# A change to a kernel

A Trainium2 kernel in raw Bass. Each change is traced through the code before it is run; then its result is given, and at the end why.

## The inputs

From the reference program:

~~~python
kernel_name = 'mk_vit_tower_d1_tok_img768_r4_baa32f'
~~~

The reference program's inputs, by name, type and shape:

~~~text
x: float32 [128, 3, 64, 64]
L0_tok_W: float32 [192, 768]
L0_tok_b: float32 [192]
L0_attn_W_attn: float32 [192, 576]
L0_attn_b_attn: float32 [576]
L0_attn_W_proj: float32 [192, 192]
L0_attn_b_proj: float32 [192]
L0_ffn_norm_scale: float32 [192]
L0_ffn_gate_w: float32 [16, 192]
L0_ffn_gate_b: float32 [16]
L0_ffn_mlp1_w: float32 [16, 768, 192]
L0_ffn_mlp1_b: float32 [16, 768]
L0_ffn_mlp2_w: float32 [16, 192, 384]
L0_ffn_mlp2_b: float32 [16, 192]
~~~

## The kernel

This version passes the check below. Parts that the changes do not touch are left out, as marked.

~~~python
import math
from contextlib import ExitStack
import numpy as np
import concourse.bass as bass
from concourse import mybir
ALU = mybir.AluOpType
ACT = mybir.ActivationFunctionType
AX_X = mybir.AxisListType.X
F32 = mybir.dt.float32
BF16 = mybir.dt.bfloat16
I32 = mybir.dt.int32
U32 = mybir.dt.uint32
P = 128
TOKENS = 2048
TILES = TOKENS // P
SEQ = 16
IMGS = P // SEQ
DIM = 192
HALF = DIM // 2
PATCH = 768
PCH = PATCH // P
HEADS, HD = 12, 16
HH = HEADS // 2
EXPERTS, TOPK = 16, 4
INNER = 384
ICH = INNER // P
# ... lines 27 to 33 left out
ROW = 212
W_AT, ID_AT = DIM, DIM + EXPERTS
EARLY, EARLY_TILES = 4, 10
FINAL = SLOTS - EARLY
TABLE_STEPS, EARLY_STEPS, EARLY_SOON = 29, 18, 8
GROUP = 32
PAIRS = P // GROUP
YCH = HEADS // (P // GROUP)
V_N = DIM + HD
STAGES = 7
PACKETS = 4
# ... lines 45 to 47 left out
EARLY_PAIRS = EARLY // 2
R_PAIRS = (SLOTS + 1) // 2
REST, LIN = INNER, 2 * INNER
LOADS_E = 7
# ... lines 52 to 96 left out
def build(nc, x, consts, w_tok, b_tok, w_qkv, b_qkv, w_proj, nscale, w_gate, b_gate,
          w1, b1, w2, b2, out):
    routed = nc.dram_tensor("routed_rows", (SPARE + P, ROW), F32, kind="Internal").ap()
    with ExitStack() as ctx:
        def sb(name, shape, dt=F32):
            return ctx.enter_context(nc.sbuf_tensor(name, shape, dt))
# ... lines 103 to 106 left out
        banks = [bank(f"bank{i}") for i in range(8)]
# ... lines 108 to 111 left out
        ident = const("ident")
# ... lines 113 to 119 left out
        b1_sb = sb("b1_sb", [2 * ICH * EXPERTS, P])
# ... lines 121 to 135 left out
        qk = sb("qk", [P, 2 * DIM])
        qT = sb("qT", [HALF, 2, P])
        k_spread_all = sb("k_spread", [P, 2, IMGS, HH * SEQ])
        k_spread = k_spread_all[0:HALF].rearrange("p c i (h k) -> p c (i h k)", h=HH).rearrange(
# ... lines 140 to 146 left out
        yT = sb("yT", [P, YCH, P])
# ... lines 148 to 151 left out
        packet = [sb(f"packet{i}", [P, ROW]) for i in range(PACKETS)]
        tT = sb("tT", [HALF + 1, 2, P])
        top_v, top_i = sb("top_v", [P, 8]), sb("top_i", [P, 8], U32)
        top_d, top_e, top_w = sb("top_d", [P, TOPK]), sb("top_e", [P, TOPK]), sb("top_w", [P, TOPK])
        esum, einv = sb("esum", [P, 1]), sb("einv", [P, 1])
        onehot = sb("onehot", [P, TOPK, EXPERTS])
        onehot_w = sb("onehot_w", [P, TOPK, EXPERTS])
        onehot_r = sb("onehot_r", [P, TOPK, EXPERTS])
        combT = sb("combT", [EXPERTS, P])
# ... lines 161 to 167 stand in the diff
        passed = sb("passed", [P, EXPERTS])
        of_tile = sb("of_tile", [P, 11])
        ends_at = sb("ends_at", [P, EXPERTS])
# ... lines 171 to 174 left out
        pad_to = sb("pad_to", [P, SLOTS], I32)
        table_i = sb("table_i", [1, 4, SLOTS], I32)
        ones_f = sb("ones_f", [P, EXPERTS])
        full_i, full_i2 = sb("full_i", [P, EXPERTS], I32), sb("full_i2", [P, EXPERTS], I32)
        full, fend, fjump = sb("full", [P, EXPERTS]), sb("fend", [P, EXPERTS]), sb("fjump", [P, EXPERTS])
        fpassed, fends_at, fjumped = (sb(n, [P, EXPERTS]) for n in ("fpassed", "fends_at", "fjumped"))
        of_early = sb("of_early", [P, 8])
# ... lines 182 to 188 left out
        rows += [a[:, 0:ROW] for a in (rope_c, rope_s, qk)]
# ... lines 190 to 193 left out
        row_to = sb("row_to", [P, NY], I32)
        gate_act = [k_spread_all[:, b].rearrange("p i a -> p (i a)")[:, 0:INNER] for b in range(2)]
        lin = [v_sb[:, b, 0:INNER] for b in range(2)]
        act_sb = [p_spread[:, ICH * b:ICH * (b + 1), :] for b in range(4)]
# ... lines 198 to 200 left out
        ps_e, ps_b = banks[0][:, 0:DIM], banks[0][:, 256:256 + DIM]
        ps_qk = banks[1][:, 0:2 * DIM]
        def turned(b, a, rows=HALF):
            return banks[b][0:rows, a:a + 2 * P].rearrange("p (c t) -> p c t", c=2)
        ps_yT = banks[2][:, 0:YCH * P].rearrange("p (c t) -> p c t", c=YCH)
        ps_r, ps_cnt = banks[2][:, 384:384 + EXPERTS], banks[2][:, 416:416 + EXPERTS]
        ps_qT, ps_g = turned(3, 0), banks[3][:, 256:256 + EXPERTS]
        ps_kT = turned(4, 0)
        ps_v, ps_p = banks[5][:, 0:DIM], banks[5][:, 256:256 + DIM]
# ... lines 210 to 216 stand in the diff
        ps_rT, ps_rT_early = [turned(4, 0, P), turned(5, 0, P)], [turned(4, 0, P), turned(4, 256, P)]
        ps_yo = [banks[6][:, 0:DIM], banks[7][:, 0:DIM]]
        consts_in, wtok_in, wqkv_in, wsmall_in = sem("consts_in"), sem("wtok_in"), sem("wqkv_in"), sem("wsmall_in")
        x_in = [sem("x_in0"), sem("x_in1")]
        experts_in, base_out, dump_out = sem("experts_in"), sem("base_out"), sem("dump_out")
        b1_turned = sem("b1_turned")
        setup_pool, setup_dve, setup_act = sem("setup_pool"), sem("setup_dve"), sem("setup_act")
        names = ("embedded h0_ready stats1_ready mv1_ready ve1_ready rstd1_ready xn_ready xn_turned xnT_ready "
                 "qk_done v_done rope_c_ready rope_s_ready qk_ready v_ready q_turned k_turned qT_ready k_spread_ready scores_done "
                 "half_s_ready sc1_ready rmax_ready sc2_ready prob_ready rsum_ready rinv_done rinv_ready p_pair_ready pT_ready "
                 "p_spread_ready pv_done yT_ready proj_done h1_ready stats2_ready mv2_ready "
                 "ve2_ready roots_ready base_ready gain_ready shift_ready normed_ready t_row_ready t_turned "
                 "tT_ready gated top_v_ready top_i_ready top_d_ready top_e_ready einv_ready top_w_ready "
                 "onehot_ready onehot_w_ready comb_ready token_ready chosen_ready ranked comb_turned "
                 "combT_ready b2_done base_full place_ready onehot_r_ready row_i_ready "
                 "chosen_before_ready").split()
        s = {n: sem(n) for n in names}
        scattered = [sem(f"scattered{i}") for i in range(PACKETS)]
        early_counted, early_step, early_turned, early_ready = (
            sem(n) for n in ("early_counted", "early_step", "early_turned", "early_ready"))
# ... lines 237 to 243 left out
        def wait(eng, semaphore, count):
            if not (isinstance(count, int) and count <= 0):
                eng.wait_ge(semaphore, count)
        def rows_out(t, buf):
            return (t - buf) * 16 * TOPK // PACKETS
# ... lines 249 to 251 left out
            for n in range(tiles + stages - 1):
                step(lambda k: n - k if 0 <= n - k < tiles else None,
                     lambda k, back=0: min(max(n - back - k + 1, 0), tiles), n)
# ... lines 255 to 261 stand in the diff
            def written_out(n):
                step(lambda k: n - k if 0 <= n - k < tiles else None,
                     lambda k, back=0: min(max(n - back - k + 1, 0), tiles), n)
            for n in range(begin, first):
                written_out(n)
            with eng.Fori(first, last - unroll + 1, unroll) as n0:
                for u in range(unroll):
                    step(lambda k: n0 + (u - k), lambda k, back=0: n0 + (u - k + 1 - back), u)
            for n in range(last, tiles + stages - 1):
# ... lines 271 to 275 left out
        def slots_of(pair, n):
            if pair is None:
# ... lines 278 to 282 left out
        def _(sp):
# ... lines 284 to 287 left out
            sp.dma_start(wqkv_sb[0:HALF], w_qkv).then_inc(wqkv_in, 16)
            sp.dma_start(wqkv_sb[HALF:HALF + 1, 1, :], b_qkv).then_inc(wqkv_in, 16)
            sp.dma_start(wproj_sb[:], w_proj).then_inc(wsmall_in, 16)
            sp.dma_start(nscale_bc[:], nscale.to_broadcast([P, DIM])).then_inc(wsmall_in, 16)
            sp.dma_start(wgate_sb[0:HALF], w_gate).then_inc(wsmall_in, 16)
            sp.dma_start(wgate_sb[HALF:HALF + 1, 1, :], b_gate).then_inc(wsmall_in, 16)
            sp.dma_start(b2_sb[:], b2).then_inc(wsmall_in, 16)
            sp.dma_start(b1_sb[:], b1[0].rearrange("e (c p) -> (e c) p", p=P)).then_inc(wsmall_in, 16)
# ... lines 296 to 299 left out
            def load_expert(e):
                one = bass.ds(e, 1)
                half, third = P // 2, P - HALF
                for to, col, c, at, rows_n, a, n in (
# ... lines 304 to 306 left out
                    sp.dma_start(w1_sb[to:to + rows_n, one, col:col + n], w1[at:at + rows_n, c, one, a:a + n]
                                 ).then_inc(experts_in, 16)
                sp.dma_start(w2_sb[:, bass.ds(e, 1)], w2[:, bass.ds(e, 1)]).then_inc(experts_in, 16)
            def store_base(t):
                wait(sp, s["base_full"], t + 1)
# ... lines 312 to 335 left out
            sp.wait_ge(early_ready, 1)
            sp.wait_ge(s["embedded"], TILES)
            for buf in range(PACKETS):
                sp.wait_ge(scattered[buf], 16 * TOPK * ((EARLY_TILES + PACKETS - 1 - buf) // PACKETS))
# ... lines 340 to 346 left out
            for buf in range(PACKETS):
                sp.wait_ge(scattered[buf], 16 * TOPK * TILES // PACKETS)
# ... lines 349 to 360 left out
        def _(pe):
            mm, turn = nc.tensor.matmul, nc.tensor.transpose
            def bank_free(*owed):
                for name, count in owed:
                    wait(pe, s[name], count)
            def embed(t, buf, loads):
                pe.wait_ge(x_in[buf], loads)
                for c in range(PCH):
                    last = mm(ps_e, x_sb[buf][:, c, :], wtok_sb[:, c, :], start=(c == 0), stop=(c == PCH - 1))
                last.then_inc(s["embedded"], 1)
            def turn_halves(t, dst, src, ready, done):
                pe.wait_ge(s[ready], t + 1)
                for c in range(2):
                    last = turn(dst[:, c, :], src[:, c * HALF:(c + 1) * HALF], ident)
                last.then_inc(s[done], 1)
            def rank(t):
                pe.wait_ge(s["chosen_ready"], t + 1)
                pe.wait_ge(s["chosen_before_ready"], t + 1)
                to = ranks_of(t)
                mm(to, before_bf[:], chosen[:], start=True, stop=False)
                mm(to, ones_bf[:], chosen_before[:], start=False, stop=True).then_inc(s["ranked"], 1)
                if t == EARLY_TILES:
# ... lines 383 to 389 stand in the diff
                mm(ps_qk, xnT[:, 1, :], wqkv_sb[:, 1, 0:2 * DIM], start=False, stop=True).then_inc(s["qk_done"], 1)
            def v_product(t):
                mm(ps_v, xnT[0:HALF, 0, :], wqkv_sb[0:HALF, 0, 2 * DIM:], start=True, stop=False)
                mm(ps_v, xnT[:, 1, :], wqkv_sb[:, 1, 2 * DIM:], start=False, stop=True).then_inc(s["v_done"], 1)
            def scores(t):
                pe.wait_ge(s["qT_ready"], t + 1)
                pe.wait_ge(s["k_spread_ready"], t + 1)
                n = HH * GROUP
                for c in range(2):
                    for j in range(PAIRS):
                        a = j * GROUP
                        last = mm(ps_s[a:a + GROUP, c * n:(c + 1) * n], qT[:, c, a:a + GROUP],
                                  k_spread[:, c, j].rearrange("p h i k -> p (h i k)"), start=True, stop=True)
                last.then_inc(s["scores_done"], 1)
            def project(t):
                pe.wait_ge(s["yT_ready"], t + 1)
                for c in range(YCH):
                    last = mm(ps_p, yT[:, c, :], wproj_sb[:, c, :], start=(c == 0), stop=(c == YCH - 1))
                last.then_inc(s["proj_done"], 1)
            def gate(t):
                pe.wait_ge(s["tT_ready"], t + 1)
                mm(ps_g, tT[0:HALF, 0, :], wgate_sb[0:HALF, 0, :], start=True, stop=False)
                mm(ps_g, tT[:, 1, :], wgate_sb[:, 1, :], start=False, stop=True).then_inc(s["gated"], 1)
            def experts_bias(t):
                pe.wait_ge(s["combT_ready"], t + 1)
                mm(bias_of(t), combT[:], b2_sb[:], start=True, stop=True).then_inc(s["b2_done"], 1)
            def values(t, buf):
                pe.wait_ge(s["p_spread_ready"], t + 1)
                for h in range(HEADS):
                    g, c = h % (P // GROUP), h // (P // GROUP)
                    last = mm(ps_yT[g * GROUP:(g + 1) * GROUP, c, :], v_sb[:, buf, h * HD:(h + 2) * HD],
                              p_spread[:, h, :], start=True, stop=True)
                last.then_inc(s["pv_done"], 1)
            def turn_rows(j, buf, count):
                pe.wait_ge(rows_in[buf], count)
                wait(pe, r["rT_ready"], j - 1)
                for c in range(2):
                    a = c * (DIM - P)
                    last = turn(ps_rT[buf % 2][:, c, :], rows[buf][:, a:a + P], ident)
                last.then_inc(r["rows_turned"], 1)
            def first_whole(j, buf, start):
# ... lines 431 to 435 left out
                for part, dst in enumerate((ps_glu[buf % 2], ps_lin[buf % 2])):
                    for c in range(ICH):
                        a = part * LIN + c * P
                        last = mm(dst[:, c * P:(c + 1) * P], w[:, a:a + P], t[:, part, :],
                                  start=(start and c == 0), stop=(not start and c == ICH - 1))
                return last
            def first_rest(j, buf, start):
# ... lines 443 to 448 left out
                for c in range(ICH):
                    for part, dst in enumerate(parts):
                        k = half * (1 - part)
                        last = mm(dst[:, c * P:(c + 1) * P], w[k:k + half, REST + c * P:REST + (c + 1) * P],
# ... lines 453 to 463 left out
            def second_layer(j, buf, expert):
                pe.wait_ge(r["act_ready"], j + 1)
                wait(pe, r["y_out_ready"], j - 1)
                for c in range(ICH):
                    last = mm(ps_yo[buf % 2], act_sb[buf % 4][:, c, :],
                              w2_sb[:, bass.ds(expert, 1), c, :].rearrange("p a f -> p (a f)"),
                              start=(c == 0), stop=(c == ICH - 1))
                last.then_inc(r["experts_done"], 1)
            def expert_of(j):
                return pe.value_load(table_i[0:1, 0, bass.ds(j, 1)], min_val=0, max_val=EXPERTS - 1)
            def turn_early(pair):
                for j in (2 * pair, 2 * pair + 1):
                    pe.wait_ge(rows_in[j], 16)
                    wait(pe, r["rT_ready"], 2 * pair)
                    for c in range(2):
                        a = c * (DIM - P)
                        last = turn(ps_rT_early[j % 2][:, c, :], rows[j][:, a:a + P], ident)
                    last.then_inc(r["rows_turned"], 1)
            def second_early(pair):
                experts = [expert_of(j) for j in (2 * pair, 2 * pair + 1)]
                for j, expert in zip((2 * pair, 2 * pair + 1), experts):
                    if j == 1:
                        pe.wait_ge(table_ready, 1)
# ... lines 487 to 493 stand in the diff
                    turn_halves(tile(1), ps_xT, xn, "xn_ready", "xn_turned")
                if tile(2) is not None:
                    bank_free(("qT_ready", seen(2, 1)), ("top_i_ready", seen(5, 1)))
                    turn_halves(tile(2), ps_qT, qk[:, 0:DIM], "qk_ready", "q_turned")
                    bank_free(("k_spread_ready", seen(2, 1)))
                    turn_halves(tile(2), ps_kT, qk[:, DIM:2 * DIM], "qk_ready", "k_turned")
# ... lines 500 to 506 stand in the diff
                    qk_product(tile(1))
                if tile(6) is not None:
                    bank_free(("place_ready", seen(6, 1)), ("yT_ready", seen(3, 1)))
                    if tile(6) >= TILES - 2:
                        bank_free(("h1_ready", TILES))
                    rank(tile(6))
                    if tile(6) == TILES - 1:
                        mm(ps_cnt_late, ones_bf[:], chosen[:], start=True, stop=False)
# ... lines 515 to 532 stand in the diff
                    embed(t, par, 16 * (t // 2 + 1) if isinstance(t, int) else (t - par) * 8 + 16)
                if isinstance(tile(0), int) and tile(0) == 0:
                    pe.wait_ge(consts_in, 16)
                    pe.wait_ge(wqkv_in, 32)
# ... lines 537 to 539 left out
                    pe.wait_ge(setup_dve, 3)
                if tile(5) is not None:
                    bank_free(("top_i_ready", seen(5, 1)), ("qT_ready", seen(2)))
                    gate(tile(5))
                if tile(2) is not None:
                    bank_free(("sc1_ready", seen(2, 1)), ("combT_ready", seen(6)))
                    scores(tile(2))
                if tile(6) is not None:
                    bank_free(("base_full", seen(6, 1)), ("h0_ready", seen(0)))
                    if tile(6) >= TILES - 3:
                        bank_free(("tT_ready", seen(5)))
                    if tile(6) == TILES - 1:
                        first_end(0, 0)
                        bank_free(("top_i_ready", TILES))
                        first_layer(1, 1, False)
                    experts_bias(tile(6))
                if tile(1) is not None:
                    bank_free(("v_ready", seen(1, 1)), ("h1_ready", seen(4)))
# ... lines 558 to 571 stand in the diff
            unrolled(STAGES, TILES, step)
            turn_early(1)
            first_layer(2, 2, True)
            pe.wait_ge(s["combT_ready"], TILES)
            pe.wait_ge(table_step, TABLE_STEPS)
            for i, a in enumerate((0, 1, 2, 10)):
                mm(ps_tab[:, i * FINAL:(i + 1) * FINAL], of_tile[0:FINAL, a:a + 1], ident[0:FINAL, 0:FINAL],
                   start=True, stop=True)
            mm(ps_valid, of_tile[0:FINAL, 3:4].to_broadcast([FINAL, P]), ident[0:FINAL, 0:FINAL],
               start=True, stop=True).then_inc(table_turned, 1)
            first_layer(3, 3, False)
            pe.wait_ge(s["base_full"], TILES)
# ... lines 584 to 586 left out
            for j in (EARLY, EARLY + 1):
                turn_rows(j, j, 16)
            def r_step(pair, seen, n):
                for i, (j, buf) in enumerate(slots_of(pair(1), n - 1)):
                    first_layer(j, buf, i == 0)
                if isinstance(pair(2), int) and pair(2) < EARLY_PAIRS:
                    experts = []
                else:
                    experts = [expert_of(j) for j, buf in slots_of(pair(2), n - 2)]
# ... lines 596 to 601 left out
        def _(act):
            def copy(dst, src):
                return nc.scalar.activation(dst, src, ACT.Copy)
            for tile_T in (xnT, tT):
                act.wait_ge(setup_pool, 1)
                copy(tile_T[HALF:HALF + 1, 1, :], ones_bf[HALF:HALF + 1, :]).then_inc(setup_act, 1)
            def move(t, dst, src, done, free, ready):
                act.wait_ge(s[done], t + 1)
                wait(act, s[free], t)
                copy(dst, src).then_inc(s[ready], 1)
            def spread_keys(t):
                act.wait_ge(s["k_turned"], t + 1)
                wait(act, s["scores_done"], t)
                for h in range(HH):
                    last = nc.scalar.activation(
                        k_spread[:, :, :, h], ps_kT.rearrange("p c (j i k) -> p c j i k", j=PAIRS, i=2),
                        ACT.Copy, scale=const("head", HALF)[:, h:h + 1])
                last.then_inc(s["k_spread_ready"], 1)
            def spread_probs(t):
                act.wait_ge(s["pT_ready"], t + 1)
                wait(act, s["pv_done"], t)
                for j in range(PAIRS):
                    a = j * GROUP
                    last = copy(p_spread[a:a + GROUP, :, a:a + GROUP], pT[a:a + GROUP])
                last.then_inc(s["p_spread_ready"], 1)
            def gate(j, buf):
                b = buf % 2
                act.wait_ge(r["first_done"], j + 1)
                wait(act, r["act_ready"], j - 1)
                for c in range(ICH):
                    a = c * P
                    last = nc.scalar.activation(gate_act[b][:, a:a + P], ps_glu[b][:, a:a + P], ACT.Silu,
                                                bias=w1_now[b][:, GLU_B + c:GLU_B + c + 1], scale=ALPHA)
                last.then_inc(r["gate_ready"], 1)
            def copy_w1(j, buf, expert):
                wait(act, r["first_done"], j - 1)
                wait(act, r["gate_ready"], j - 1)
                wait(act, r["lin_ready"], j - 1)
                copy(w1_now[buf % 2][:], w1_sb[:, bass.ds(expert, 1), :].rearrange("p a f -> p (a f)")
                     ).then_inc(r["w1_ready"], 1)
# ... lines 642 to 644 left out
            def note_weight(j, buf, expert):
                wait(act, r["y_out_ready"], j - NX + 1)
                nc.scalar.activation(row_w[:, buf:buf + 1], rows[buf][:, bass.ds(expert + W_AT, 1)], ACT.Copy,
                                     scale=1.0 / ALPHA).then_inc(r["noted"], 1)
            def experts_early(pair):
                return [act.value_load(table_i[0:1, 0, bass.ds(j, 1)], min_val=0, max_val=EXPERTS - 1)
                        for j in (2 * pair, 2 * pair + 1)]
            def turned_early(pair):
                for j in (2 * pair, 2 * pair + 1):
                    act.wait_ge(r["rows_turned"], 2 * pair + 2)
                    copy(rT[j % 2][:], ps_rT_early[j % 2]).then_inc(r["rT_ready"], 1)
            def step(tile, seen, n):
                if tile(3) is not None:
# ... lines 658 to 662 left out
                if tile(1) is not None:
                    move(tile(1), xnT[0:HALF], ps_xT, "xn_turned", "v_done", "xnT_ready")
                if tile(2) is not None:
                    move(tile(2), qT[:], ps_qT, "q_turned", "scores_done", "qT_ready")
                    t = tile(2)
# ... lines 668 to 692 stand in the diff
                    act.wait_ge(s["gain_ready"], t + 1)
                    wait(act, s["t_row_ready"], t)
                    nc.scalar.activation(normed[:], h1[:], ACT.Identity, bias=shift[:, 0:1], scale=roots[:, 0:1]
                                         ).then_inc(s["normed_ready"], 1)
                    nc.scalar.activation(h0[:, t, :], h1[:], ACT.Identity, bias=shift[:, 1:2], scale=gain[:]
                                         ).then_inc(s["base_ready"], 1)
                if tile(5) is not None:
                    t = tile(5)
# ... lines 701 to 708 stand in the diff
            copy_w1(2, 2, experts[2])
            turned_early(1)
            gate(1, 1)
            copy_w1(3, 3, experts[3])
            for j in range(EARLY):
                note_weight(j, j, experts[j])
            gate(2, 2)
            gate(3, 3)
            act.wait_ge(table_ready, 1)
            new = [(j, j) for j in (EARLY, EARLY + 1)]
            experts = experts_early(EARLY_PAIRS)
            for at, e in zip(new, experts):
                copy_w1(*at, e)
            for at in new:
                turned_rows(*at)
            for at, e in zip(new, experts):
                note_weight(*at, e)
            def r_step(pair, seen, n):
                new, old = slots_of(pair(0), n), slots_of(pair(1), n - 1)
                experts = [act.value_load(table_i[0:1, 0, bass.ds(j, 1)], min_val=0, max_val=EXPERTS - 1)
                           for j, buf in new]
                for at in old[0:1]:
                    gate(*at)
                for at, e in list(zip(new, experts))[0:1 if old else 2]:
# ... lines 733 to 744 left out
        def _(dve):
# ... lines 746 to 748 left out
            V.tensor_copy(before_bf[:], const("before")).then_inc(setup_dve, 1)
            V.tensor_copy(head_i[:], const("heads"))
            V.tensor_copy(token_i[:], const("token")).then_inc(setup_dve, 1)
# ... lines 752 to 754 left out
            V.tensor_scalar(nscale_bc[:], nscale_bc[:], T_SCALE, None, ALU.mult).then_inc(setup_dve, 1)
            dve.wait_ge(setup_dve, 3)
# ... lines 757 to 760 left out
            def embed_add(t):
                dve.wait_ge(s["embedded"], t + 1)
                V.tensor_tensor(h0_of(t), ps_e, btok_bc[:], ALU.add).then_inc(s["h0_ready"], 1)
            def embed_stats(t):
                dve.wait_ge(s["h0_ready"], t + 1)
# ... lines 766 to 776 left out
            def rope_products(t):
# ... lines 778 to 785 left out
                V.tensor_tensor(rope_s[:].rearrange("p (h f u) -> p h f u", h=2 * HEADS, u=2),
                                view[:, :, :, ::-1], sin, ALU.mult).then_inc(s["rope_s_ready"], 1)
            def rope_add(t):
                dve.wait_ge(s["rope_s_ready"], t + 1)
                wait(dve, s["k_turned"], t)
                V.tensor_tensor(qk[:], rope_c[:], rope_s[:], ALU.add).then_inc(s["qk_ready"], 1)
# ... lines 792 to 797 left out
            def score_second(t):
                of_pair = ps_s.rearrange("p (h i k) -> p h i k", h=HEADS, i=2)
                dve.wait_ge(s["half_s_ready"], t + 1)
                V.scalar_tensor_tensor(sc1[:], of_pair[:, :, 1], const("own")[:, 1:2], half_s[:], ALU.mult, ALU.add
                                       ).then_inc(s["sc1_ready"], 1)
            def score_max(t):
                dve.wait_ge(s["sc1_ready"], t + 1)
# ... lines 805 to 832 left out
            def attn_add(t):
                dve.wait_ge(s["proj_done"], t + 1)
                wait(dve, s["base_ready"], t)
                wait(dve, s["normed_ready"], t)
                V.tensor_tensor(h1[:], ps_p, h0_of(t), ALU.add).then_inc(s["h1_ready"], 1)
            def attn_stats(t):
                dve.wait_ge(s["h1_ready"], t + 1)
                alone(dve)
                V.bn_stats(stats2[:], h1[:]).then_inc(s["stats2_ready"], 1)
            def attn_aggr(t):
# ... lines 843 to 845 left out
            def norm2(t):
                dve.wait_ge(s["normed_ready"], t + 1)
                wait(dve, scattered[t % PACKETS], rows_out(t, t % PACKETS))
                V.tensor_tensor(packet[t % PACKETS][:, 0:DIM], normed[:], nscale_bc[:], ALU.mult
                                ).then_inc(s["t_row_ready"], 1)
            def top_max(t):
                dve.wait_ge(s["gated"], t + 1)
                alone(dve)
                V.max(top_v[:], ps_g).then_inc(s["top_v_ready"], 1)
            def top_index(t):
                dve.wait_ge(s["top_v_ready"], t + 1)
                alone(dve)
                V.max_index(top_i[:], top_v[:], ps_g).then_inc(s["top_i_ready"], 1)
# ... lines 859 to 861 left out
            def mark_experts(t):
                dve.wait_ge(s["top_i_ready"], t + 1)
# ... lines 864 to 881 left out
            def combine(t):
                dve.wait_ge(s["onehot_w_ready"], t + 1)
                V.tensor_reduce(packet[t % PACKETS][:, W_AT:W_AT + EXPERTS], onehot_w[:].rearrange("p k e -> p e k"), AX_X, ALU.add
                                ).then_inc(s["comb_ready"], 1)
            def note_token(t):
                V.tensor_copy(packet[t % PACKETS][:, ID_AT:ID_AT + 1].bitcast(I32), token_i[:, t:t + 1]
                              ).then_inc(s["token_ready"], 1)
            def place_all(t):
# ... lines 890 to 892 left out
                V.tensor_tensor(place[:], ranks_of(t), const("region"), ALU.add).then_inc(s["place_ready"], 1)
                V.tensor_tensor(chosen_before[:], chosen_before[:], chosen[:], ALU.add
                                ).then_inc(s["chosen_before_ready"], 1)
            def place_chosen(t):
                dve.wait_ge(s["place_ready"], t + 1)
# ... lines 898 to 907 stand in the diff
                dve.wait_ge(s["b2_done"], t + 1)
                dve.wait_ge(s["base_ready"], t + 1)
                bt = base[:, bass.ds(t, 1), :].rearrange("p a d -> p (a d)")
                V.tensor_tensor(bt, bt, bias_of(t), ALU.add).then_inc(s["base_full"], 1)
            def linear(j, buf):
# ... lines 913 to 915 left out
                V.tensor_tensor(lin[b].rearrange("p (c t) -> p c t", c=ICH),
                                ps_lin[b][:, 0:INNER].rearrange("p (c t) -> p c t", c=ICH),
                                w1_now[b][:, LIN_B:LIN_B + ICH].unsqueeze(2).to_broadcast([P, ICH, P]), ALU.add
# ... lines 919 to 929 left out
            def weigh(j, buf):
# ... lines 931 to 933 left out
                V.scalar_tensor_tensor(row_to[:, buf % NY:buf % NY + 1], rows[buf][:, ID_AT:ID_AT + 1].bitcast(I32),
# ... lines 935 to 939 left out
            def etab(needs, op, *args):
                if needs:
                    dve.wait_ge(early_step, needs)
                op(*args).then_inc(early_step, 1)
                early_made[0] += 1
            e_column = [of_early[:, i:i + 1] for i in range(8)]
# ... lines 946 to 951 stand in the diff
                etab(3, V.tensor_tensor_scan, fend[:], ones_f[:], full[:], 0.0, ALU.mult, ALU.add)
                etab(3, V.tensor_scalar, fjump[:], full[:], -float(P), float(REGION), ALU.mult, ALU.add)
                etab(4, V.tensor_scalar, fpassed[:], fend[:], const("tile_e"), None, ALU.is_le)
                etab(4, V.tensor_scalar, fends_at[:], fend[:], const("next_e"), None, ALU.is_equal)
                etab(4, V.tensor_scalar, capped[:, 1:EXPERTS + 1], fend[:], float(EARLY), float(P), ALU.min, ALU.mult)
                assert early_made[0] == EARLY_SOON
            def early_table():
# ... lines 959 to 967 left out
                etab(14, V.tensor_copy, pad_to[:, 0:EARLY], zero_row[:, 0:EARLY])
                assert early_made[0] == EARLY_STEPS
            def early_done():
                dve.wait_ge(early_turned, 1)
                V.tensor_copy(table_i[:, :, 0:EARLY], ps_etab.rearrange("p (a j) -> p a j", a=4)).then_inc(early_ready, 1)
            def first_biases():
                dve.wait_ge(b1_turned, 1)
                dve.wait_ge(experts_in, 16 * LOADS_E * EXPERTS)
                b1_now = ps_b1.rearrange("p (e g c) -> p e g c", e=EXPERTS, g=2)
                V.tensor_scalar(w1_sb[:, :, GLU_B:GLU_B + ICH], b1_now[:, :, 0], ALPHA, None, ALU.mult).then_inc(setup_dve, 1)
                V.tensor_scalar(w1_sb[:, :, LIN_B:LIN_B + ICH], b1_now[:, :, 1], 1.0, None, ALU.add).then_inc(setup_dve, 1)
            def step(tile, seen, n):
# ... lines 980 to 985 stand in the diff
                at(6, top_weights)
                at(3, prob_inverse)
                at(3, prob_inverse_own)
# ... lines 989 to 991 left out
                at(6, combine)
                at(6, note_token)
                at(1, rope_products)
# ... lines 995 to 1011 stand in the diff
                at(0, embed_stats)
                at(5, top_max)
                at(0, embed_aggr)
# ... lines 1015 to 1069 left out
            V.tensor_copy(table_i[:, :, EARLY:SLOTS], ps_tab.rearrange("p (a j) -> p a j", a=4)).then_inc(table_ready, 1)
# ... lines 1071 to 1089 left out
        def _(pool):
# ... lines 1091 to 1095 left out
            for buf in packet:
# ... lines 1097 to 1106 left out
            def scatter(t, k0, k1):
                buf = t % PACKETS
                pool.wait_ge(s["row_i_ready"], t + 1)
                pool.wait_ge(s["comb_ready"], t + 1)
                pool.wait_ge(s["token_ready"], t + 1)
# ... lines 1112 to 1118 stand in the diff
                alone(pool)
                G.indirect_dma_start(out=routed, out_offset=bass.IndirectOffsetOnAxis(
                    ap=head_i[:, i:i + 1].bitcast(U32), axis=0),
                    in_=zero_row[:], in_offset=None).then_inc(added[i], 16)
# ... lines 1123 to 1146 left out
            def step(tile, seen, n):
                late, now = n - STAGES, n - STAGES + 1
                drained = n > TILES + 2
                if tile(3) is not None and n < TILES:
                    normalise(tile(3))
                if 0 <= late and not drained:
                    scatter(late, 2, TOPK)
                if tile(4) is not None:
                    attn_roots(tile(4))
                if tile(0) is not None:
                    embed_root(tile(0))
                if 2 <= n < 2 + ADDS:
# ... lines 1159 to 1165 stand in the diff
            pool.wait_ge(base_out, 16 * TILES)
            pool.wait_ge(dump_out, 16)
            pool.wait_ge(table_ready, 1)
            def r_step(tile, seen, n):
                if tile(2) is not None:
# ... lines 1171 to 1175 left out
                    if isinstance(j, int) and j == EARLY:
# ... lines 1177 to 1187 left out
                    G.indirect_dma_start(out=out, out_offset=bass.IndirectOffsetOnAxis(
                        ap=row_to[:, b % NY:b % NY + 1].bitcast(U32), axis=0),
# ... lines 1190 to 1234 left out
~~~

## The check

Each version is built for the chip and then run in the instruction-level simulator with its race detector on. The run must end, and the outputs must be finite and agree with the reference within bounds. A version can fail by a data race, a semaphore race, a deadlock, NaN or inf, wrong values, a read of memory that it has not written, or a refusal by the build. The simulator fills memory that was never written with NaN and refuses most reads of bytes that still belong to an earlier tile.

## Change 1, to the kernel above

~~~diff
--- before.py
+++ after.py
@@ -161,7 +161,7 @@
         chosen = sb("chosen", [P, EXPERTS], BF16)
         chosen_before = sb("chosen_before", [P, EXPERTS], BF16)
         place = sb("place", [P, EXPERTS])
-        row_i = [sb(f"row_i{i}", [P, TOPK], I32) for i in range(2)]
+        row_i = [sb(f"row_i{i}", [P, TOPK], I32) for i in range(PACKETS)]
         cnt = sb("cnt", [P, EXPERTS])
         cnt_i, cnt_i2 = sb("cnt_i", [P, EXPERTS], I32), sb("cnt_i2", [P, EXPERTS], I32)
         ntile, tend = sb("ntile", [P, EXPERTS]), sb("tend", [P, EXPERTS])
@@ -210,7 +210,8 @@
         ps_xT, ps_tT = turned(6, 0), turned(6, 256)
         ps_s, ps_cT = banks[7][:, 0:HEADS * GROUP], banks[7][0:EXPERTS, 384:384 + P]
         ps_b_late, ps_r_late, ps_cnt_late = banks[6][:, 0:DIM], banks[5][:, 0:EXPERTS], banks[5][:, 32:32 + EXPERTS]
-        ps_full, ps_etab = banks[2][:, 432:432 + EXPERTS], banks[1][0:1, 0:4 * EARLY]
+        ps_full, ps_etab = banks[2][:, 432:432 + EXPERTS], banks[4][0:1, 256:256 + 4 * EARLY]
+        ps_r_drain, ps_cT_drain = banks[1][:, 0:EXPERTS], banks[6][0:EXPERTS, 0:P]
         ps_tab, ps_valid = banks[7][0:1, 0:4 * FINAL], banks[7][:, 384:384 + FINAL]
         ps_b1 = banks[4][:, 0:2 * ICH * EXPERTS]
         ps_glu, ps_lin = [banks[0], banks[1]], [banks[2], banks[3]]
@@ -255,7 +256,9 @@
         def bias_of(t):
             return ps_b_late if t >= TILES - 3 else ps_b
         def ranks_of(t):
-            return ps_r_late if t >= TILES - 2 else ps_r
+            return ps_r_late if t >= TILES - 2 else ps_r_drain if t >= TILES - 5 else ps_r
+        def turned_weights_of(t):
+            return ps_cT_drain if TILES - 5 <= t < TILES - 3 else ps_cT
         def pipeline(eng, stages, tiles, step, unroll, looped=None, begin=0):
             first = -(-stages // unroll) * unroll
             last = first + ((looped or tiles) - first) // unroll * unroll
@@ -383,7 +386,7 @@
                     mm(ps_full, ones_bf[:], chosen_before[:], start=True, stop=True).then_inc(early_counted, 1)
             def turn_weights(t):
                 pe.wait_ge(s["comb_ready"], t + 1)
-                turn(ps_cT, packet[t % PACKETS][:, W_AT:W_AT + EXPERTS], ident).then_inc(s["comb_turned"], 1)
+                turn(turned_weights_of(t), packet[t % PACKETS][:, W_AT:W_AT + EXPERTS], ident).then_inc(s["comb_turned"], 1)
             def qk_product(t):
                 pe.wait_ge(s["xnT_ready"], t + 1)
                 mm(ps_qk, xnT[0:HALF, 0, :], wqkv_sb[0:HALF, 0, 0:2 * DIM], start=True, stop=False)
@@ -487,7 +490,75 @@
                         pe.wait_ge(pad_to_ready, 1)
                     second_layer(j, j, expert)
             pe.wait_ge(wtok_in, 16)
+            def drain_ranks(t):
+                bank_free(("place_ready", t), ("rope_s_ready", TILES))
+                rank(t)
+            def drain_weights(t):
+                bank_free(("combT_ready", t), ("tT_ready", t + 2) if t < TILES - 3 else ("sc1_ready", TILES))
+                turn_weights(t)
+            def drain_project(t):
+                bank_free(("h1_ready", t), ("v_ready", TILES))
+                project(t)
+            def drain_turn(t):
+                bank_free(("tT_ready", t), ("xnT_ready", TILES), ("combT_ready", min(t - 1, TILES - 3)))
+                turn_halves(t, ps_tT, packet[t % PACKETS], "t_row_ready", "t_turned")
+            def drain_gate(t):
+                bank_free(("top_i_ready", t), ("qT_ready", TILES))
+                gate(t)
+            def drain_bias(t):
+                bank_free(("base_full", t), ("h0_ready", TILES))
+                if t >= TILES - 3:
+                    bank_free(("tT_ready", t + 2))
+                experts_bias(t)
+            def drain_values(t):
+                bank_free(("yT_ready", t), ("place_ready", TILES - 5))
+                values(t, t % 2)
+            def drain(n):
+                last = TILES - 1
+                if n == TILES + 1:
+                    bank_free(("qT_ready", last), ("top_i_ready", last - 3))
+                    turn_halves(last, ps_qT, qk[:, 0:DIM], "qk_ready", "q_turned")
+                    bank_free(("k_spread_ready", last))
+                    turn_halves(last, ps_kT, qk[:, DIM:2 * DIM], "qk_ready", "k_turned")
+                    drain_turn(last - 3)
+                    drain_ranks(last - 4)
+                    drain_project(last - 2)
+                    drain_gate(last - 3)
+                    drain_weights(last - 4)
+                    bank_free(("sc1_ready", last), ("combT_ready", last - 4))
+                    scores(last)
+                    pe.wait_ge(early_step, 1)
+                    drain_values(last - 1)
+                    drain_bias(last - 4)
+                elif n == TILES + 2:
+                    drain_turn(last - 2)
+                    drain_ranks(last - 3)
+                    drain_project(last - 1)
+                    drain_values(last)
+                    drain_weights(last - 3)
+                    bank_free(("k_spread_ready", TILES))
+                    turn(ps_b1, b1_sb[:], ident[0:2 * ICH * EXPERTS, 0:2 * ICH * EXPERTS]).then_inc(b1_turned, 1)
+                    pe.wait_ge(early_step, EARLY_STEPS)
+                    for i in range(4):
+                        turned = mm(ps_etab[:, i * EARLY:(i + 1) * EARLY], of_early[0:EARLY, i:i + 1],
+                                    ident[0:EARLY, 0:EARLY], start=True, stop=True)
+                    turned.then_inc(early_turned, 1)
+                    drain_gate(last - 2)
+                    drain_project(last)
+                    drain_bias(last - 3)
+                else:
+                    drain_turn(last - 1)
+                    drain_ranks(last - 2)
+                    drain_weights(last - 2)
+                    drain_gate(last - 1)
+                    drain_bias(last - 2)
+                    pe.wait_ge(early_ready, 1)
+                    pe.wait_ge(setup_dve, 5)
+                    pe.wait_ge(experts_in, 16 * LOADS_E * EXPERTS)
+                    turn_early(0)
             def step(tile, seen, n):
+                if TILES < n < TILES + 4:
+                    return drain(n)
                 par = n % 2
                 if tile(1) is not None:
                     bank_free(("xnT_ready", seen(1, 1)), ("tT_ready", seen(5, 1)))
@@ -500,7 +571,7 @@
                 if tile(5) is not None:
                     bank_free(("tT_ready", seen(5, 1)), ("xnT_ready", seen(1)))
                     if tile(5) == TILES - 1:
-                        bank_free(("base_full", TILES - 2))
+                        bank_free(("base_full", TILES - 2), ("combT_ready", TILES - 3))
                     turn_halves(tile(5), ps_tT, packet[tile(5) % PACKETS], "t_row_ready", "t_turned")
                 if tile(1) is not None:
                     bank_free(("rope_s_ready", seen(1, 1)))
@@ -515,18 +586,9 @@
                         mm(ps_cnt_late, ones_bf[:], chosen_before[:], start=False, stop=True).then_inc(counted, 1)
                     bank_free(("combT_ready", seen(6, 1)), ("sc1_ready", seen(2, 1)))
                     turn_weights(tile(6))
-                if n == TILES + 2:
-                    bank_free(("k_spread_ready", TILES))
-                    turn(ps_b1, b1_sb[:], ident[0:2 * ICH * EXPERTS, 0:2 * ICH * EXPERTS]).then_inc(b1_turned, 1)
                 if tile(4) is not None:
                     bank_free(("h1_ready", seen(4, 1)), ("v_ready", seen(1, 1)))
                     project(tile(4))
-                if n == TILES + 2:
-                    pe.wait_ge(early_step, EARLY_STEPS)
-                    for i in range(4):
-                        last = mm(ps_etab[:, i * EARLY:(i + 1) * EARLY], of_early[0:EARLY, i:i + 1], ident[0:EARLY, 0:EARLY],
-                                  start=True, stop=True)
-                    last.then_inc(early_turned, 1)
                 if tile(0) is not None:
                     t = tile(0)
                     bank_free(("h0_ready", seen(0, 1)), ("base_full", seen(6, 1)))
@@ -558,14 +620,7 @@
                     v_product(tile(1))
                 if tile(3) is not None:
                     bank_free(("yT_ready", seen(3, 1)), ("place_ready", seen(6)))
-                    if n == TILES + 1:
-                        pe.wait_ge(early_step, 1)
                     values(tile(3), (n - 3) % 2)
-                if n == TILES + 3:
-                    pe.wait_ge(early_ready, 1)
-                    pe.wait_ge(setup_dve, 5)
-                    pe.wait_ge(experts_in, 16 * LOADS_E * EXPERTS)
-                    turn_early(0)
                 if n == TILES + 4:
                     bank_free(("place_ready", TILES - 2), ("base_full", TILES - 3))
                     first_begin(0, 0)
@@ -668,25 +723,41 @@
                     act.wait_ge(s["v_done"], t + 1)
                     wait(act, s["pv_done"], t - 1)
                     copy(v_sb[:, t % 2, 0:DIM], ps_v).then_inc(s["v_ready"], 1)
-                if tile(5) is not None:
-                    move(tile(5), tT[0:HALF], ps_tT, "t_turned", "gated", "tT_ready")
-                if tile(4) is not None:
-                    move(tile(4), yT[:], ps_yT, "pv_done", "proj_done", "yT_ready")
-                if tile(2) is not None:
-                    spread_keys(tile(2))
-                if tile(6) is not None:
-                    move(tile(6), combT[:], ps_cT, "comb_turned", "b2_done", "combT_ready")
-                if n == TILES + 3:
-                    act.wait_ge(early_ready, 1)
-                    act.wait_ge(setup_dve, 5)
-                    act.wait_ge(experts_in, 16 * LOADS_E * EXPERTS)
-                    experts = experts_early(0)
-                    for j in range(2):
-                        copy_w1(j, j, experts[j])
-                if n == TILES + 4:
-                    turned_early(0)
-                if tile(3) is not None:
-                    spread_probs(tile(3))
+                last = TILES - 1
+                def turn_t():
+                    if tile(5) is not None:
+                        move(tile(5), tT[0:HALF], ps_tT, "t_turned", "gated", "tT_ready")
+                def turn_y(t):
+                    move(t, yT[:], ps_yT, "pv_done", "proj_done", "yT_ready")
+                def turn_comb():
+                    if tile(6) is not None:
+                        move(tile(6), combT[:], turned_weights_of(tile(6)), "comb_turned", "b2_done", "combT_ready")
+                if n <= TILES:
+                    turn_t()
+                    if tile(4) is not None:
+                        turn_y(tile(4))
+                    if tile(2) is not None:
+                        spread_keys(tile(2))
+                    turn_comb()
+                    if tile(3) is not None:
+                        spread_probs(tile(3))
+                elif n == TILES + 1:
+                    turn_y(last - 2)
+                    turn_t()
+                    spread_keys(last)
+                    spread_probs(last - 1)
+                    turn_comb()
+                elif n == TILES + 2:
+                    turn_y(last - 1)
+                    turn_t()
+                    spread_probs(last)
+                    turn_y(last)
+                    turn_comb()
+                else:
+                    turn_t()
+                    turn_comb()
+                    if n == TILES + 4:
+                        turned_early(0)
                 if tile(4) is not None:
                     t = tile(4)
                     act.wait_ge(s["shift_ready"], t + 1)
@@ -701,8 +772,14 @@
                     act.wait_ge(s["top_d_ready"], t + 1)
                     wait(act, s["top_w_ready"], t)
                     nc.scalar.activation(top_e[:], top_d[:], ACT.Exp, accum_out=esum[:]).then_inc(s["top_e_ready"], 1)
+                if n == TILES + 3:
+                    act.wait_ge(early_ready, 1)
+                    act.wait_ge(setup_dve, 5)
+                    act.wait_ge(experts_in, 16 * LOADS_E * EXPERTS)
+                    copy_w1(0, 0, experts_early(0)[0])
                 if n == TILES + 4:
                     nc.scalar.activation(spare_w[:], spare_w[:], ACT.Silu)
+                    copy_w1(1, 1, experts_early(0)[1])
             unrolled(STAGES, TILES, step)
             gate(0, 0)
             experts = experts_early(0) + experts_early(1)
@@ -898,10 +975,9 @@
                 V.tensor_tensor(onehot_r[:], onehot[:], place[:].unsqueeze(1).to_broadcast(pke), ALU.mult
                                 ).then_inc(s["onehot_r_ready"], 1)
             def place_sum(t):
-                buf = t % 2
+                buf = t % PACKETS
                 dve.wait_ge(s["onehot_r_ready"], t + 1)
-                if t >= 2:
-                    dve.wait_ge(scattered[(t - 2) % PACKETS], rows_out(t + PACKETS - 2, (t - 2) % PACKETS))
+                wait(dve, scattered[buf], rows_out(t, buf))
                 with nc.allow_low_precision("row numbers are whole"):
                     V.tensor_reduce(row_i[buf][:], onehot_r[:], AX_X, ALU.add).then_inc(s["row_i_ready"], 1)
             def add_bias(t):
@@ -946,6 +1022,7 @@
             def early_counts():
                 dve.wait_ge(early_counted, 1)
                 dve.wait_ge(s["ranked"], EARLY_TILES + 2)
+                dve.wait_ge(s["yT_ready"], TILES - 2)
                 etab(0, V.tensor_scalar, full_i[:], ps_full, 0.0, None, ALU.add)
                 etab(1, V.tensor_scalar, full_i2[:], full_i[:], P.bit_length() - 1, None, ALU.logical_shift_right)
                 etab(2, V.tensor_copy, full[:], full_i2[:])
@@ -980,6 +1057,10 @@
                 def at(stage, work, *buf):
                     if tile(stage) is not None:
                         work(tile(stage), *buf)
+                if n == TILES + 3:
+                    at(4, attn_add)
+                    at(4, attn_stats)
+                    at(4, attn_aggr)
                 at(6, mark_experts)
                 at(6, choose_experts)
                 at(3, prob_sum)
@@ -995,17 +1076,24 @@
                 at(3, turn_probs)
                 if n == TILES + 1:
                     early_counts()
+                if n > TILES + 1:
+                    at(6, place_all)
+                    at(6, place_chosen)
+                    at(6, place_sum)
                 if n == TILES + 2:
                     early_table()
                 if n == TILES + 3:
                     first_biases()
-                at(4, attn_add)
-                at(4, attn_stats)
-                at(6, place_all)
-                at(4, attn_aggr)
+                if n < TILES + 3:
+                    at(4, attn_add)
+                    at(4, attn_stats)
+                    if n < TILES + 2:
+                        at(6, place_all)
+                    at(4, attn_aggr)
                 at(1, rope_add)
-                at(6, place_chosen)
-                at(6, place_sum)
+                if n < TILES + 2:
+                    at(6, place_chosen)
+                    at(6, place_sum)
                 if n == TILES + 2:
                     early_done()
                 at(0, embed_add)
@@ -1112,7 +1200,7 @@
                 alone(pool)
                 for k in range(k0, k1):
                     G.indirect_dma_start(out=routed, out_offset=bass.IndirectOffsetOnAxis(
-                        ap=row_i[t % 2][:, k:k + 1].bitcast(U32), axis=0),
+                        ap=row_i[t % PACKETS][:, k:k + 1].bitcast(U32), axis=0),
                         in_=packet[buf][:], in_offset=None).then_inc(scattered[buf], 16)
             def clear_head(i):
                 pool.wait_ge(setup_dve, 3)
@@ -1159,7 +1247,9 @@
                     clear_head(n - 2)
                 if 0 <= now and not drained:
                     pool.wait_ge(s["pv_done"], tile(3) + 1)
-                    scatter(now, 0, 2 if n < TILES + 2 else TOPK)
+                    scatter(now, 0, 2)
+                if n == TILES + 3:
+                    scatter(late, 2, TOPK)
                 if drained:
                     scatter(now, 0, TOPK)
             unrolled(STAGES, TILES, step)
~~~

### Trace

1. Hunks in order.
 - `row_i` grows from 2 to 4 buffers.
 - `ps_etab` moves from bank 1 to bank 4, cols 256:272. New `ps_r_drain` sits in bank 1, cols 0:16, and `ps_cT_drain` in bank 6, cols 0:128.
 - `ranks_of` sends t = 11..13 to bank 1. `turned_weights_of` sends t = 11, 12 to bank 6.
 - PE: a hand-ordered `drain(n)` covers n = 17, 18, 19. There is one extra wait for `turn_halves(15)`, and the old `n == TILES + k` blocks for k = 1, 2 and 3 are removed.
 - ACT: the moves are reordered from n = 17, and `copy_w1(0)` and `copy_w1(1)` go later.
 - DVE: `place_sum` takes new buffers and a new wait, `early_counts` gains `yT_ready >= 14`, `place_*` goes earlier at n >= 18, and `attn_*` goes first at n = 19.
 - Pool: `row_i[t % PACKETS]`, and `scatter(12)` is split over n = 18 and 19.

2. Are n and t plain integers? The printed body loops `for n in range(tiles + stages - 1)`, so n = 0..21 and `tile(k)` is an int. The chained comparison and `% PACKETS` are therefore ordinary Python. In `drain`, `turned = mm(...)` is a local name and no call of the outer `turned` occurs there. `last` stays 15.

3. Are all tiles covered?
 - n = 17: q/k 15, turn 12, rank 11, project 13, gate 12, weights 11, scores 15, values 14, bias 11.
 - n = 18: turn 13, rank 12, project 14, values 15, weights 12, gate 13, project 15, bias 12.
 - n = 19: turn 14, rank 13, weights 13, gate 14, bias 13.
 - n = 20: the normal step has tile(5) = 15 and tile(6) = 14. At n = 21, tile(6) = 15.
 Nothing is lost or doubled. Project 15 and values 15 come one step early, and ACT matches with `turn_y(14)` and `turn_y(15)` at n = 18.

4. Bank 1. Does rank 11 overwrite q/k products still being read? `("rope_s_ready", TILES)` waits for the last reader. Ranks 12 and 13 wait `place_ready` 12 and 13. The next user is `first_layer(1, 1)` at n = 21, after `place_ready >= TILES - 2` = 14, which means tile 13 was read. Clean.

5. Bank 2.
 - `early_counts` reads `ps_full` on DVE. ACT's last earlier read is `turn_y(13)`, covered by the new `yT_ready >= 14`. PE writes next in `values(14)`, behind `early_step >= 1`.
 - Rank 11 is already in bank 1, and rank 10 was read by `place_ready >= 11`, which `drain_values` waits for.
 - `values(15)` waits `yT_ready` 15.
 - `first_begin` at n = 20 follows `h1_ready` 16, which implies `turn_y(15)`.

6. Bank 4. `ps_b1` takes 2*3*16 = 96 columns (0:96), so it does not overlap 256:272. The b1 turn waits `k_spread_ready` 16. The four table products follow on PE. Their start flag clears bits, not data, as the Trainium skill's PSUM page states, so the b1 data survives. DVE reads etab only after `early_turned`. `turn_early(0)` overwrites both regions, behind `early_ready >= 1` and `setup_dve >= 5` (3 + the two increments of `first_biases`). Closed.

7. Bank 6 is the riskiest.
 - Weights 11: `combT_ready` 11 and `tT_ready` 13, so ACT has read turn 12. `xnT_ready` 16 was waited just before.
 - Turn 13: `combT_ready` min(12, 13) = 12, so weights 11 have been read.
 - Weights 12: `tT_ready` 14.
 - Turn 14: `combT_ready` 13.
 - Bias 13, in bank 6 cols 0:192: `tT_ready` 15, plus `combT_ready` 14 inside `experts_bias`.
 - Turn 15 at n = 20: `base_full` 14 and `combT_ready` 13.
 - Bias 14: `tT_ready` 16.
 Each ACT or DVE reader is finished before PE writes the bank.

8. Bank 7. `scores(15)` waits `combT_ready` 11. Is 11 enough, where 12 was asked before? Tile 10 is the last in `ps_cT`, and 11 and 12 go to bank 6, so it is. Weights 13 return to bank 7 after `sc1_ready` 16, and ACT reads via `turned_weights_of(13)` = `ps_cT`. Consistent.

9. Banks 0, 3 and 5. Biases 11 and 12 use bank 0 with `base_full` t and `h0_ready` 16. Gates wait `top_i_ready` t and `qT_ready` 16, and the q turn waits `top_i_ready` 12 with gate 11 the last one issued. Projects wait `h1_ready` t and `v_ready` 16; rank 14 waits `h1_ready` 16.

10. Deadlock at n = 17. DVE `early_counts` needs `ranked` 12 and `yT_ready` 14. Rank 11 needs `chosen_ready` 12 (DVE, earlier in the step) and `place_ready` 11. `turn_y(13)` needs `pv_done` 14, met at n = 16, and `proj_done` 13. ACT reaches it after q 15 and v 15, both fed by work of n = 16 and the first PE lines of 17. `project(13)` follows. `values(14)` needs `spread_probs(14)`, which needs `k_turned` 16 and `pT_ready` 15; `turn_probs(14)` is issued before `early_counts`. No cycle.

11. Deadlock at n = 18. `values(15)` needs `turn_probs(15)`, placed before the DVE `place_all(12)`. `place_all(12)` needs rank 12, already issued. `turn_y(15)` needs `pv_done` 16 and `proj_done` 15, that is project 14, before values 15 on PE. The tables need `early_step` 18; DVE reaches `early_table` after `place_sum(12)`, which waits scatter 8 only. `attn_add(14)` needs project 14, also issued. `early_done` needs the table products, which need nothing later. `project(15)` needs `h1_ready` 15 from `attn_add(14)`. Progress holds.

12. n = 19. `attn_add(15)` stands first on DVE and waits `base_ready` 15 and `normed_ready` 15. These come from ACT in n = 18 for tile 14, after `turn_y(15)` and `turn_comb(12)`. Comb 12 needs `comb_turned` 13, fed by DVE's `combine(12)` in n = 18. Does ACT need a DVE operation now behind `attn_add(15)`? Pool's `attn_roots(14)` runs in n = 18; who makes gain and shift is in lines left out, and nothing printed puts them behind it.

13. n = 19 to 21. `copy_w1(0)` follows ACT's tile 14 Exp, which needs gate 14, issued by PE before `turn_early(0)`. At n = 20, `first_begin(0, 0)` comes after turn 15, rank 14, weights 14 and gate 15, which is all that ACT needs before and around `turned_early(0)`. `copy_w1(1)` serves `first_layer(1)` at n = 21. Both table loads follow `early_ready` in the same queue.

14. Scatter. `place_sum(t)` writes `row_i[t % 4]` after `scattered[buf] >= 16*(t - buf)`: t = 0 none, t = 4 64, t = 15 192. Each tile adds 4*16 = 64, so this is tile t - 4 in full. Can a later tile's increments fill the count? `norm2(t)` waits the same value before the packet exists, so no scatter of tile t is in flight. Tile 12 runs k = 0, 1 at n = 18 and k = 2, 3 at n = 19; tiles 13, 14 and 15 follow whole. At n = 19 `tile(3) + 1` is not evaluated, since `drained` is true. The final 256 per buffer holds.

15. Space and operands: `row_i` adds 2*16 bytes per partition. `ps_cT_drain` [16, 128] matches `combT` [16, 128]. PE writes PSUM in fp32, and ACT and DVE read it, all legal.

16. Weighing: no fault found. The riskiest access is weights 11 and 12 in bank 6 between the t-row turns, closed by `("tT_ready", t + 2)` and `("combT_ready", min(t - 1, TILES - 3))`. The remaining doubt is `attn_add(15)` going first at n = 19, with helper lines left out. The forecast is a pass.

Verdict before the run: it passes the check (chance of passing: 86 in 100).

### Result

The version passed the check. It also gave the right result on a Trainium2 chip.

## Why change 1 passed

A near version failed with a data race:

~~~text
PsumBankConflict: PSUM bank conflict (core 0): DVE READ(bank2) and the earlier Activation READ(bank2) both use PSUM bank 2, partitions 0-31, and nothing orders them: the earlier instruction is Activation instruction #286 and engine DVE is only synchronized with Activation instructions through #283.
Prior Instruction I-6096 : ACT Activation wait:S[proj_done]>=13 out=[dt.float32@yT_set:[[384, 128], [1, 384]]] in=[dt.float32@bank2_set:[[512, 128], [1, 384]], 0, 1, 0] func=ActivationFunctionType.Copy  update:S[yT_ready]++1
[cut]
~~~

From that version to this one:

~~~diff
--- before.py
+++ after.py
@@ -1023,4 +1023,5 @@
                 dve.wait_ge(early_counted, 1)
                 dve.wait_ge(s["ranked"], EARLY_TILES + 2)
+                dve.wait_ge(s["yT_ready"], TILES - 2)
                 etab(0, V.tensor_scalar, full_i[:], ps_full, 0.0, None, ALU.add)
                 etab(1, V.tensor_scalar, full_i2[:], full_i[:], P.bit_length() - 1, None, ALU.logical_shift_right)
~~~

The most fragile place is bank 2 at n = 17. `ps_full` and `ps_yT` share it, and DVE's `early_counts` reads the first while ACT's `turn_y(13)` reads the second. The Trainium skill's PSUM page says any two different engines on one bank and quadrant collide, read against read included.

In the passing kernel the order came through PE. `early_counts` waits `s["ranked"]` at `EARLY_TILES + 2` = 12, which is rank 11. Before that rank, PE waited `("yT_ready", seen(3, 1))`, which at n = 17 is 17 - 1 - 3 + 1 = 14, so ACT's read of tile 13 was over.

This change puts rank 11 in `ps_r_drain` (bank 1). In its `bank_free`, `drain_ranks` waits only `place_ready` and `rope_s_ready`, so `ranked` 12 no longer implies `yT_ready` 14. The added `dve.wait_ge(s["yT_ready"], TILES - 2)` restores the order directly.

The near version lacks only that line. Its message names a DVE read of bank 2 against ACT instruction I-6096, a copy from `bank2_set` to `yT_set` after `proj_done>=13`. That is the move of tile 13, whose increment makes `yT_ready` 14. DVE was synchronized only through ACT #283, and the copy is #286. PE's `values(14)` cannot collide in bank 2 with the read of `ps_full`, because it follows `early_step` 1.

The trace in hindsight. Step 5 decided it: it names `turn_y(13)` as ACT's last earlier read and closes it with `yT_ready >= 14`. It does not say that rank 11 carried this order before.

Step 3 is false in "Project 15 and values 15 come one step early". Only project 15 is early (n = 18 instead of 19). Values 15 is stage 3, so n = 18 is its usual step.

Step 12 rested partly on left-out lines about gain and shift. The pass settles its doubt about `attn_add(15)` standing first at n = 19: no deadlock in the simulator or on the chip. Step 16 ranks bank 6 riskiest; the run shown names bank 2.

To carry over. When a matmul moves to another PSUM bank and drops its old bank-free waits, check which other engine relied on its semaphore for those waits. Two engines that only read the old bank, in the same quadrant, still need an order.
